# Attention, two feed-forward layers and role-selected adapters with layer normalisation

A Trainium2 kernel in raw Bass, and a series of changes to it. Each change is traced through the code, then its result is given.

The kernel first multiplies projection weights into product blocks, then walks over NT = 8 tiles of 512 tokens through attention and two wide feed-forward layers, and stores the clipped result `z` by batch in DRAM. Most float32 matmul operands are split into a high part by ScalarE and a low part by the vector engine, and `mm3` on the tensor engine adds three products of those parts in PSUM. A last phase takes the batches in pairs of equal role: the sync engine loads each pair into one of four `zs` slots, and a down-projection, a Gelu, an up-projection with residual, and a normalisation with the role's gamma and beta follow. Every engine runs its own instruction stream, and hand-placed semaphore counts order the loads, splits, matmuls and stores.

## The inputs

The reference program's inputs, by name, type and shape:

~~~text
x: float32 [64, 64, 512]
itok_B_17_1546: int32 [64]
itok_B_1_2: int32 [64]
_lenS: int32 [64]
L0_cond_Wq: float32 [512, 512]
L0_cond_Wk: float32 [512, 512]
L0_cond_Wv: float32 [512, 512]
L0_cond_Wp: float32 [512, 512]
L0_cond_bp: float32 [512]
L0_cond_cW1: float32 [512, 2048]
L0_cond_cb1: float32 [2048]
L0_cond_cW2: float32 [2048, 512]
L0_cond_cb2: float32 [512]
L0_cond_mW1: float32 [1024, 2048]
L0_cond_mb1: float32 [2048]
L0_cond_mW2: float32 [2048, 512]
L0_cond_mb2: float32 [512]
L1_cond_W_down: float32 [3, 512, 256]
L1_cond_b_down: float32 [3, 256]
L1_cond_W_up: float32 [3, 256, 512]
L1_cond_b_up: float32 [3, 512]
L1_cond_gamma: float32 [3, 512]
L1_cond_beta: float32 [3, 512]
~~~

## The kernel

This version passes the check below. Parts that the changes do not touch are left out, as marked.

~~~python
from contextlib import ExitStack
import concourse.bass as bass
from concourse import mybir
P = 128
F32 = mybir.dt.float32
F32R = mybir.dt.float32r
I32 = mybir.dt.int32
ALU = mybir.AluOpType
ACT = mybir.ActivationFunctionType
AX_X = mybir.AxisListType.X
B, S, D = 64, 64, 512
H = 4 * D
R, KD = 3, 256
TOK = 512
NT = B * S // TOK
BT = TOK // S
DC = D // P
JH = H // P
NP = TOK // P
SCALE = float(D) ** -0.5
LN_EPS = 1e-5
W1_STAGE, W1_RING, W2_RING = 4, 8, 2
W1_AHEAD = 4
QT, QA, QC, QM = DC, DC, JH, 2 * JH
Q_PRE = QT + QA + QC
Q_ITER = QT + QM + QA + QC
G_PRE = DC + DC + JH
G_ITER = DC + JH + DC + JH
LATE = B - BT
NG = 2 * R
NPAIR = B // 2 + 2 * (R // 2)
NSLOT = 2 * NPAIR
UNROLL = 4
LOOPS = (NPAIR - 3) // UNROLL
CB1, MB1, BP, CB2, MB2 = 0, JH, 2 * JH, 2 * JH + DC, 2 * JH + 2 * DC
NBIAS = 2 * JH + 3 * DC
def program(nc, xT, xk, w1c, w1m, w2c, w2m, wqT, wkT, wvT, wp, bias, target, role,
            wd, wu, bd, bu, gamma, beta, out):
    wa_dram = nc.dram_tensor("wa_blocks", (2 * DC, P, D), F32).ap()
    z_dram = nc.dram_tensor("z_by_batch", (B, P, DC * S), F32).ap()
    ctx = ExitStack()
    with ctx:
        def sb(name, shape, dt=F32, on=ctx):
            return on.enter_context(nc.sbuf_tensor(name, shape, dt))
        def sem(name):
            return ctx.enter_context(nc.semaphore(name))
        def f32(ap):
            return ap.bitcast(F32)
        def hl(name, shape, on=ctx):
            return sb(name + "_hi", shape, F32R, on), sb(name + "_lo", shape, F32R, on)
        bias_sb = sb("bias_sb", [P, NBIAS])
        ident = sb("ident", [P, P])
        iota_p = sb("iota_p", [P, DC])
        iota_f = sb("iota_f", [P, NSLOT])
        ohb = sb("ohb", [P, DC, B])
        first_t = sb("first_t", [1, NPAIR], I32)
        second_t = sb("second_t", [1, NPAIR], I32)
        role_t = sb("role_t", [1, NPAIR], I32)
        brow = sb("brow", [2, R, KD + D], F32R)
        mhalf = sb("mhalf", [P, 1])
        ones2f = sb("ones2f", [2, P])
        ones2 = sb("ones2", [2, P], F32R)
        early = ExitStack()
        x_st = sb("x_st", [P, DC, TOK], on=early)
        x_hl = sb("x_hi_lo", [P, 2, DC, TOK], F32R, early)
        x_hi, x_lo = x_hl[:, 0], x_hl[:, 1]
        xk_st = sb("xk_st", [P, 2, D], on=early)
        xk_hi, xk_lo = hl("xk", [P, D], early)
        t_hi, t_lo = hl("t", [P, DC, TOK], early)
        y_hi, y_lo = hl("y", [P, DC, TOK], early)
        with ExitStack() as tile0:
            role_i = sb("role_i", [B, 1], I32, tile0)
            role_f = sb("role_f", [B, 1], on=tile0)
            batch_f = sb("batch_f", [B, 3], on=tile0)
# ... lines 75 to 77 left out
            ones = sb("ones", [B, B], on=tile0)
            even = sb("even", [B, B // 2], on=tile0)
            flags = sb("flags", [B, B // 2], on=tile0)
            half = sb("half", [B, NG], on=tile0)
            start = sb("start", [B, NG], on=tile0)
            rank_r = sb("rank_r", [B, NG], on=tile0)
            rank = sb("rank", [B, 1], on=tile0)
            slot1 = sb("slot1", [B, NSLOT], on=tile0)
            slots = sb("slots", [1, 3, NPAIR, 2], on=tile0)
            empty = sb("empty", [1, NPAIR, 2], on=tile0)
            fill = sb("fill", [1, 3, NPAIR], on=tile0)
            pick = sb("pick", [1, 3, NPAIR], on=tile0)
            rows_f = sb("rows_f", [R, KD + D], on=tile0)
            rows_hi, rows_lo = hl("rows", [R, KD + D], tile0)
            wv_st = sb("wv_st", [P, DC, D], on=tile0)
        main = ExitStack()
        cf = sb("cf", [P, DC, TOK], on=main)
        zt = sb("zt", [P, 2, TOK], on=main)
        h_hi, h_lo = hl("h", [P, 2, TOK], main)
        w2_hi, w2_lo = hl("w2", [P, W2_RING, D], main)
        w2_st = sb("w2_st", [P, W2_RING, D], on=main)
        w1_st = sb("w1_st", [P, W1_STAGE, D], on=main)
        w1_hi, w1_lo = hl("w1", [P, W1_RING, D], main)
        a_hi, a_lo = hl("a", [P, DC, TOK], main)
        c_hi, c_lo = hl("c", [P, DC, TOK], main)
        xr = sb("xr", [P, DC, TOK], on=main)
# ... lines 104 to 137 left out
        def bank(name):
            return ctx.enter_context(nc.psum_tensor(name, [P, 512], F32))
# ... lines 140 to 143 left out
        def s_parts(bank):
            return bank[:, 0:2 * P].rearrange("p (h n) -> p h n", h=2)
        def pt_part(bank):
            return bank[:, 2 * P:3 * P]
        def y_parts(bank):
            return bank[:].rearrange("p (c h n) -> p c h n", c=2, h=2)
# ... lines 150 to 168 left out
        y_mm, y_sum, y_hi_s, y_lo_s = sem("y_mm"), sem("y_summed"), sem("y_hi_ready"), sem("y_lo_ready")
        cf_s, c_hi_s, c_lo_s = sem("cms_f32"), sem("cms_hi_ready"), sem("cms_lo_ready")
        xr_loaded, xr_sum = sem("xr_loaded"), sem("xr_summed")
        zt_s, z_ready, z_stored = sem("z_unclipped"), sem("z_ready"), sem("z_stored")
        const_in, const_s, pool_c = sem("constants_loaded"), sem("dve_constants"), sem("pool_constants")
        ohb_s, zero_p = sem("onehot_bias"), sem("p_exp_zeroed")
        qk_loaded = [sem(f"wq_wk_loaded{k}") for k in range(DC)]
        wv_loaded, wp_loaded = sem("wv_loaded"), sem("wp_loaded")
        qw_hi, qw_lo = sem("projection_hi"), sem("projection_lo")
        wa_mm, wa_out, wa_stored = sem("product_mm"), sem("product_out"), sem("product_stored")
        sort_in, sort_v, sort_mm, sorted_s = sem("roles_loaded"), sem("sort_vector"), sem("sort_mm"), sem("order_ready")
        l1_loaded, l1_hi, l1_lo = [sem("down_loaded"), sem("up_loaded")], sem("adapter_hi"), sem("adapter_lo")
        rows_loaded = sem("bias_rows_loaded")
        row_hi, row_lo, row_in = sem("bias_row_hi"), sem("bias_row_lo"), sem("bias_row_moved")
        gb_loaded, ones_s, mhalf_s = sem("gamma_beta_loaded"), sem("ones_ready"), sem("minus_half")
        zl = [sem(f"z_loaded{k}") for k in range(4)]
        zh_s, zl_s = sem("z_hi_split"), sem("z_lo_split")
        d_mm, gelu_s, ht_mm, ht_hi_s, ht_lo_s = sem("down_mm"), sem("gelu_done"), sem("ht_mm"), sem("ht_hi_ready"), sem("ht_lo_ready")
        u_mm, st_s, mv_s, ve_s = sem("up_mm"), sem("stats"), sem("mean_var"), sem("var_eps")
        rstd_s, yg_s, yo_s = sem("rstd"), sem("times_gamma"), sem("row_ready")
        a_stored = [sem(f"first_stored{k}") for k in range(UNROLL)]
        b_stored = [sem(f"second_stored{k}") for k in range(UNROLL)]
        zb_rows = zb[:].rearrange("p b c s -> p (b c s)").rearrange("p (k n) -> p k n", k=DC)
        def bcol(col):
            return bias_sb[:, col:col + 1]
        block = ctx.enter_context(nc.Block())
        @block.sync
        def _(sp):
            for k in range(DC):
                sp.dma_start(xr[:, k, :], wqT[:, k, :]).then_inc(qk_loaded[k], 16)
                sp.dma_start(zb_rows[:, k, :], wkT[:, k, :]).then_inc(qk_loaded[k], 16)
            sp.dma_start(x_st[:], xT[0]).then_inc(x0_loaded, 16)
            sp.dma_start(wv_st[:], wvT).then_inc(wv_loaded, 16)
            sp.dma_start(role_i[:], role).then_inc(sort_in, 16)
            sp.dma_start(bias_sb[:], bias).then_inc(const_in, 16)
            sp.dma_start(tgt_i[:], target.to_broadcast([P, B])).then_inc(const_in, 16)
            sp.wait_ge(qw_lo, 2 * DC)
            sp.dma_start(zb_rows, wp).then_inc(wp_loaded, 16)
            sp.wait_ge(row_lo, 1)
            for r in range(R):
                sp.dma_start(f32(brow[0:1, r, :]), f32(rows_hi[r:r + 1, :])).then_inc(row_in, 16)
                sp.dma_start(f32(brow[1:2, r, :]), f32(rows_lo[r:r + 1, :])).then_inc(row_in, 16)
            for k in range(2):
                sp.wait_ge(wa_out, DC * (k + 1))
                sp.dma_start(wa_dram[k * DC:(k + 1) * DC].rearrange("j p n -> p j n"), w1_st[:]).then_inc(wa_stored, 16)
            sp.wait_ge(wa_stored, 32)
            def load_w1(q, k, src, reuse=True):
                if reuse:
                    sp.wait_ge(w1_lo_s, q - (W1_STAGE - 1))
                sp.dma_start(w1_st[:, k % W1_STAGE, :], src).then_inc(w1_loaded[k % W1_STAGE], 16)
            def load_w2(n, k, src, reuse=True):
                if reuse:
                    sp.wait_ge(w2_lo_s, n - (W2_RING - 1))
                sp.dma_start(w2_st[:, k % W2_RING, :], src).then_inc(w2_loaded[k % W2_RING], 16)
            def head(q, n_end, src, w2_last, w2_next):
                for c in range(W1_AHEAD):
                    load_w1(q + c, c, src[c])
                    if w2_last is w2c:
                        load_w2(n_end - 3 + c, JH - 3 + c, w2_last[JH - 3 + c] if c < 3 else w2_next[0])
                    elif c % 2:
                        load_w2(n_end - 1 + c // 2, JH - 1 + c // 2, w2_last[JH - 1] if c == 1 else w2_next[0])
            def body_m(q, n):
                for k in range(W1_AHEAD, QM):
                    load_w1(q + k, k, w1m[k])
                    if k % 2:
                        j = (k - W1_AHEAD) // 2 + 1
                        load_w2(n + j, j, w2m[j])
            def body_c(q, n):
                for k in range(W1_AHEAD, QC):
                    load_w1(q + k, k, w1c[k])
                    load_w2(n + k - 3, k - 3, w2c[k - 3], reuse=not (isinstance(n, int) and k - 3 < W2_RING))
# ... lines 240 to 258 left out
            n_end = n + JH
            def load_z(n, slot):
                for k, table in enumerate((first_t, second_t)):
                    b = sp.value_load(table[0:1, bass.ds(n, 1)], min_val=0, max_val=B - 1)
                    sp.dma_start(zs[:, slot, k, :, :].rearrange("p c s -> p (c s)"),
                                 z_dram[bass.ds(b, 1)].rearrange("o p f -> (o p) f")).then_inc(zl[slot], 16)
            def store_second(n, u):
                b = sp.value_load(second_t[0:1, bass.ds(n, 1)], min_val=0, max_val=B - 1)
                dst = out[bass.ds(b, 1)].rearrange("o s d -> (o s) d")
                sp.wait_ge(a_stored[u % UNROLL], (n - u % UNROLL) * (16 // UNROLL) + 16)
                sp.dma_start(dst, yo[S:2 * S, u % UNROLL, :]).then_inc(b_stored[u % UNROLL], 16)
            sp.wait_ge(sorted_s, 3)
            sp.wait_ge(z_stored, (NT - 1) * 16)
            sp.wait_ge(xr_sum, NT * DC)
            sp.wait_ge(c_lo_s, NT * DC)
            for n in range(4):
                load_z(n, n)
            sp.wait_ge(w1_lo_s, q + QM)
            sp.wait_ge(w2_lo_s, n_end)
            sp.dma_start(gam[:], gamma.to_broadcast([P, R, D])).then_inc(gb_loaded, 16)
            sp.dma_start(bet[:], beta.to_broadcast([P, R, D])).then_inc(gb_loaded, 16)
            for n in range(2):
                sp.wait_ge(zl_s, n + 1)
                load_z(n + 4, n)
            def unit(m, u, load):
                if load:
                    sp.wait_ge(zl_s, m + 3)
                    load_z(m + 6, (u + 2) % 4)
                if not isinstance(m, int) or m:
                    store_second(m - 1, u + UNROLL - 1)
            sp.wait_ge(z_stored, NT * 16)
            unit(0, 0, True)
            sp_loops = (NPAIR - 7) // UNROLL
            with sp.Fori(0, sp_loops) as k:
                for u in range(UNROLL):
                    unit(k * UNROLL + (u + 1), u + 1, True)
            for m in range(sp_loops * UNROLL + 1, NPAIR):
                unit(m, m, m + 6 < NPAIR)
            store_second(NPAIR - 1, NPAIR - 1)
            for u in range(UNROLL):
                sp.wait_ge(b_stored[u], 16 * ((NPAIR - 1 - u) // UNROLL + 1))
        @block.gpsimd
        def _(pool):
            pool.dma_start(rows_f[:, 0:KD], bd).then_inc(rows_loaded, 16)
            pool.dma_start(rows_f[:, KD:KD + D], bu).then_inc(rows_loaded, 16)
            nc.gpsimd.memset(ident[:], 0.0).then_inc(pool_c, 1)
            nc.gpsimd.memset(before[:], 1.0).then_inc(pool_c, 1)
            nc.gpsimd.memset(mhalf[:], -0.5).then_inc(mhalf_s, 1)
            pool.wait_ge(pool_c, 2)
            pool.wait_ge(mhalf_s, 1)
            nc.gpsimd.affine_select(out=ident[:], in_=ident[:], compare_op=ALU.not_equal, fill=1.0,
                                    base=0, pattern=[[-1, P]], channel_multiplier=1).then_inc(pool_c, 1)
            nc.gpsimd.affine_select(out=before[:], in_=before[:], compare_op=ALU.is_gt, fill=0.0,
                                    base=0, pattern=[[1, B]], channel_multiplier=-1).then_inc(pool_c, 1)
            nc.gpsimd.iota(iota_p[:], pattern=[[P, DC]], base=0, channel_multiplier=1,
                           allow_small_or_imprecise_dtypes=True).then_inc(pool_c, 1)
            nc.gpsimd.iota(iota_f[:], pattern=[[1, NSLOT]], base=0, channel_multiplier=0,
# ... lines 316 to 318 left out
            def load_xk(t, p):
                pool.dma_start(xk_st[:, p % 2, :], xk[bass.ds(t * NP + p, 1)].rearrange("o p d -> (o p) d")
                               ).then_inc(xk_loaded[p % 2], 16)
# ... lines 322 to 328 left out
            with pool.Fori(0, NT - 1) as i:
# ... lines 330 to 333 left out
                nxt = (i + 2) % NT
                pool.dma_start(x_st[:], xT[bass.ds(nxt, 1)].rearrange("o p c n -> (o p) c n")).then_inc(x_loaded, 16)
                pool.wait_ge(z_ready, i * DC + DC)
                pool.dma_start(z_dram[bass.ds(i * BT, BT)].rearrange("b p f -> p b f"),
                               zb[:].rearrange("p b c s -> p b (c s)")).then_inc(z_stored, 16)
                pool.wait_ge(z_stored, i * 16 + 16)
                pool.dma_start(xr[:], xT[bass.ds(i + 1, 1)].rearrange("o p c n -> (o p) c n")).then_inc(xr_loaded, 16)
            pool.wait_ge(x_lo_s, (NT + 1) * DC)
            pool.dma_start(l1_st[:], wd.rearrange("p r k n -> p r (k n)")).then_inc(l1_loaded[0], 16)
# ... lines 343 to 345 left out
            pool.dma_start(z_dram[(NT - 1) * BT:NT * BT].rearrange("b p f -> p b f"),
                           zb[:].rearrange("p b c s -> p b (c s)")).then_inc(z_stored, 16)
            def inverse_std(n, slot):
                pool.wait_ge(ve_s, n + 1)
                nc.gpsimd.tensor_tensor(rstd[:, slot:slot + 1], veps[:, slot:slot + 1], mhalf[:],
                                        ALU.pow).then_inc(rstd_s, 1)
            def store_first(n, u):
                b = pool.value_load(first_t[0:1, bass.ds(n, 1)], min_val=0, max_val=B - 1)
                dst = out[bass.ds(b, 1)].rearrange("o s d -> (o s) d")
                pool.wait_ge(yo_s, n + 1)
                pool.dma_start(dst, yo[0:S, u % UNROLL, :]).then_inc(a_stored[u % UNROLL], 16)
# ... lines 357 to 369 left out
        def _(act):
            for k in range(DC):
                act.wait_ge(qk_loaded[k], 32)
                nc.scalar.copy(t_hi[:, k, :], xr[:, k, :]).then_inc(qw_hi, 1)
                nc.scalar.copy(y_hi[:, k, :], zb_rows[:, k, :]).then_inc(qw_hi, 1)
            def product(m):
                act.wait_ge(wa_mm, m + 1)
# ... lines 377 to 382 left out
            def split_w1(q, k):
                if isinstance(q, int) and q < 2 * DC:
                    act.wait_ge(wa_out, DC if q < DC else 2 * DC)
                else:
                    act.wait_ge(w1_loaded[k % W1_STAGE], (q - 2 * DC - k % W1_STAGE) * (16 // W1_STAGE) + 16)
                nc.scalar.copy(w1_hi[:, k % W1_RING, :], w1_st[:, k % W1_STAGE, :]).then_inc(w1_hi_s, 1)
            def split_w2(n, k):
                act.wait_ge(w2_loaded[k % W2_RING], (n - k % W2_RING) * (16 // W2_RING) + 16)
                act.wait_ge(acc_mm, n - 1)
                nc.scalar.copy(w2_hi[:, k % W2_RING, :], w2_st[:, k % W2_RING, :]).then_inc(w2_hi_s, 1)
            def split_x(t, c):
                if isinstance(t, int) and t == 0:
                    act.wait_ge(x0_loaded, 16)
                else:
                    act.wait_ge(x_loaded, t * 16)
                nc.scalar.copy(x_hi[:, c, :], x_st[:, c, :]).then_inc(x_hi_s, 1)
            def softmax(m):
                act.wait_ge(nmx_s, m + 1)
                for k in range(2):
                    r = slice(k * S, (k + 1) * S)
                    ins = nc.scalar.activation(pe_[r, r], s_sb[r, :], ACT.Exp, bias=nmx[r, :], scale=SCALE,
                                               accum_out=rs[r, :])
                ins.then_inc(exp_s, 1)
            def split_xk(m, p):
                act.wait_ge(xk_loaded[p % 2], (m - p % 2) * 8 + 16)
                nc.scalar.copy(xk_hi[:], xk_st[:, p % 2, :]).then_inc(xk_hi_s, 1)
            def split_pt(m, bank):
                act.wait_ge(pt_mm, m + 1)
                nc.scalar.copy(pt_hl[:, 0], pt_part(bank)).then_inc(pt_hi_s, 1)
            def split_y(m, p, h):
                act.wait_ge(y_sum, m * 2 + h + 1)
                nc.scalar.copy(y_hi[:, 2 * h:2 * h + 2, p * P:(p + 1) * P], y_sb[:, 2 * h:2 * h + 2]).then_inc(y_hi_s, 1)
            def attention(m, s):
                p = s // 4
# ... lines 417 to 424 left out
            def stage_a(g, q, pos):
                for c in range(DC):
                    act.wait_ge(h_mm, g + c + 1)
                    nc.scalar.activation(a_hi[:, c, :], hb[c % 2][:], ACT.Identity,
                                         bias=bcol(BP + c)).then_inc(h_hi_s, 1)
                    split_w1(q + c + W1_AHEAD, pos + c + W1_AHEAD)
            def gelu(g, j, col):
                act.wait_ge(h_mm, g + j + 1)
                act.wait_ge(h_lo_s, g + j - 1)
                nc.scalar.activation(h_hi[:, j % 2, :], hb[j % 2][:], ACT.Gelu, bias=bcol(col + j))
                nc.scalar.activation(hf[:, j % 2, :], hb[j % 2][:], ACT.Gelu,
                                     bias=bcol(col + j)).then_inc(h_hi_s, 1)
            def stage_c(g, q, pos, n, x_next):
                for j in range(JH):
                    split_w1(q + j + W1_AHEAD, pos + j + W1_AHEAD)
                    gelu(g, j, CB1)
                    split_w2(n + j + 1, j + 1)
                    if 4 <= j < 4 + DC:
                        split_x(x_next, j - 4)
            def stage_m(g, q, pos, n, pair, last=False):
                for j in range(JH):
                    for k in (2 * j, 2 * j + 1):
# ... lines 447 to 453 left out
                    if last:
                        split_l1(j)
                        if j >= JH - 2:
                            split_z(j - (JH - 2), j - (JH - 2))
            def split_l1(j):
                for load, w, j0 in ((0, wd_hi, 4), (1, wu_hi, 10)):
                    if j0 <= j < j0 + R:
                        act.wait_ge(l1_loaded[load], 16)
                        nc.scalar.copy(w[:, j - j0].rearrange("p k n -> p (k n)"), l1_st[:, j - j0, :]).then_inc(l1_hi, 1)
            def split_z(n, u):
                if isinstance(n, int) and n < 2:
                    act.wait_ge(l1_lo, 2 * R)
                slot = u % 4
                act.wait_ge(zl[slot], (n - slot) * 8 + 32)
                src = zs[:, slot].rearrange("p k c s -> p c k s")
                nc.scalar.copy(z_hi[:, u % 2].rearrange("p c (k s) -> p c k s", k=2), src)
                nc.scalar.copy(zf[:, slot].rearrange("p c (k s) -> p c k s", k=2), src).then_inc(zh_s, 1)
            def cms_hi(t):
                for c in range(DC):
                    act.wait_ge(cf_s, t * DC + c + 1)
                    nc.scalar.copy(c_hi[:, c, :], cf[:, c, :]).then_inc(c_hi_s, 1)
            for c in range(DC):
                split_x(0, c)
            for m in (1, 3):
                product(m)
            for k in range(DC):
                split_w1(k, k)
            act.wait_ge(wv_loaded, 16)
            for c in range(DC):
                act.wait_ge(h_mm, c + 1)
                nc.scalar.copy(t_hi[:, c, :], hb[c % 2][:]).then_inc(h_hi_s, 1)
                if c == 0:
                    act.wait_ge(wp_loaded, 16)
                nc.scalar.copy(a_hi[:, c, :], wv_st[:, c, :]).then_inc(qw_hi, 1)
                nc.scalar.copy(c_hi[:, c, :], zb_rows[:, c, :]).then_inc(qw_hi, 1)
            act.wait_ge(zero_p, 1)
            softmax(0)
# ... lines 491 to 507 left out
            act.wait_ge(w2_loaded[0], 16)
            nc.scalar.copy(w2_hi[:, 0, :], w2_st[:, 0, :]).then_inc(w2_hi_s, 1)
            for j in range(JH):
                split_w1(QT + QA + j + W1_AHEAD, j + W1_AHEAD)
                gelu(2 * DC, j, CB1)
                if j == 0:
                    act.wait_ge(w2_loaded[1], 16)
                    nc.scalar.copy(w2_hi[:, 1, :], w2_st[:, 1, :]).then_inc(w2_hi_s, 1)
                else:
                    split_w2(j + 1, j + 1)
                if 4 <= j < 4 + DC:
                    split_x(1, j - 4)
            with act.Fori(0, NT - 1) as i:
# ... lines 521 to 523 left out
                for c in range(DC):
                    for e in ((), (0, 1), (2,), (3,))[c]:
                        act.wait_ge(cf_s, i * DC + e + 1)
                        nc.scalar.copy(c_hi[:, e, :], cf[:, e, :]).then_inc(c_hi_s, 1)
                    act.wait_ge(h_mm, g + c + 1)
                    nc.scalar.copy(t_hi[:, c, :], hb[c % 2][:]).then_inc(h_hi_s, 1)
                    split_w1(q + c + W1_AHEAD, c + W1_AHEAD)
                stage_m(g + DC, q + QT, QT, n, i * NP + NP)
# ... lines 532 to 535 left out
            stage_m(g, q, 0, n, None, last=True)
            def gelu_pair(n, slot):
                act.wait_ge(d_mm, n + 1)
                nc.scalar.activation(hs[:, slot, :], d_ps[slot][:, 0:KD], ACT.Gelu).then_inc(gelu_s, 1)
            def unit(n, u, z, d):
                act.wait_ge(ht_mm, n + 1)
                nc.scalar.copy(ht_hi[:, u % 2, :], ht_ps[u % 2][:, 0:KD]).then_inc(ht_hi_s, 1)
                if z:
                    split_z(n + 2, u + 2)
                if d:
                    gelu_pair(n + 1, (u + 1) % 2)
# ... lines 547 to 555 left out
        def _(dve):
# ... lines 557 to 559 left out
            def split_projection(n, lo, hi, src):
                dve.wait_ge(qw_hi, n + 1)
                nc.vector.tensor_tensor(lo, src, f32(hi), ALU.subtract).then_inc(qw_lo, 1)
# ... lines 563 to 568 left out
            def product(k):
                dve.wait_ge(wa_mm, k + 1)
                nc.vector.tensor_copy(w1_st[:, :, k * P:(k + 1) * P],
                                      acc[k][:].rearrange("p (j n) -> p j n", j=DC)).then_inc(wa_out, 1)
            def onehot_bias():
                dve.wait_ge(const_in, 32)
                nc.vector.tensor_copy(tgt_f[:], tgt_i[:]).then_inc(const_s, 1)
                dve.wait_ge(const_s, 2)
                for c in range(DC):
                    nc.vector.tensor_scalar(ohb[:, c, :], tgt_f[:], iota_p[:, c:c + 1], bcol(CB2 + c),
                                            ALU.is_equal, ALU.add).then_inc(ohb_s, 1)
            did = [0]
            def link(ins):
                did[0] += 1
                ins.then_inc(sort_v, 1)
                dve.wait_ge(sort_v, did[0])
# ... lines 585 to 619 left out
            def split_w1(q, k):
                dve.wait_ge(w1_hi_s, q + 1)
                nc.vector.tensor_tensor(w1_lo[:, k % W1_RING, :], w1_st[:, k % W1_STAGE, :],
                                        f32(w1_hi[:, k % W1_RING, :]), ALU.subtract).then_inc(w1_lo_s, 1)
            def split_w2(n, k):
                dve.wait_ge(w2_hi_s, n + 1)
                nc.vector.tensor_tensor(w2_lo[:, k % W2_RING, :], w2_st[:, k % W2_RING, :],
                                        f32(w2_hi[:, k % W2_RING, :]), ALU.subtract).then_inc(w2_lo_s, 1)
            def split_x(t, c):
                dve.wait_ge(x_hi_s, t * DC + c + 1)
                nc.vector.tensor_tensor(x_lo[:, c, :], x_st[:, c, :], f32(x_hi[:, c, :]),
                                        ALU.subtract).then_inc(x_lo_s, 1)
# ... lines 632 to 642 left out
            def normalise_p(m):
                dve.wait_ge(exp_s, m + 1)
                nc.vector.reciprocal(rinv[:], rs[:]).then_inc(rinv_s, 1)
                dve.wait_ge(rinv_s, m + 1)
                nc.vector.tensor_scalar(pn[:], pe_[:], rinv[:], None, ALU.mult).then_inc(pn_s, 1)
            def split_xk(m, p):
                dve.wait_ge(xk_hi_s, m + 1)
                nc.vector.tensor_tensor(xk_lo[:], xk_st[:, p % 2, :], f32(xk_hi[:]),
                                        ALU.subtract).then_inc(xk_lo_s, 1)
            def split_pt(m, bank):
                dve.wait_ge(pt_hi_s, m + 1)
                nc.vector.tensor_tensor(pt_hl[:, 1], pt_part(bank), f32(pt_hl[:, 0]), ALU.subtract).then_inc(pt_lo_s, 1)
            def sum_y(m, h, bank):
                dve.wait_ge(y_mm, m * 2 + h + 1)
                nc.vector.reduce_sum(y_sb[:, 2 * h:2 * h + 2], y_parts(bank).rearrange("p c h n -> p c n h"),
                                     AX_X).then_inc(y_sum, 1)
            def split_y(m, p, h):
                dve.wait_ge(y_hi_s, m * 2 + h + 1)
                half = (slice(None), slice(2 * h, 2 * h + 2), slice(p * P, (p + 1) * P))
                nc.vector.tensor_tensor(y_lo[half], y_sb[:, 2 * h:2 * h + 2], f32(y_hi[half]),
                                        ALU.subtract).then_inc(y_lo_s, 1)
            def attention(m, s):
                p = s // 4
# ... lines 666 to 675 left out
            def t_lo_half(g, c):
                dve.wait_ge(h_hi_s, g + c + 1)
                nc.vector.tensor_tensor(t_lo[:, c, :], hb[c % 2][:], f32(t_hi[:, c, :]),
                                        ALU.subtract).then_inc(h_lo_s, 1)
            def stage_a(g, q, pos, between=None):
                for c in range(DC):
                    dve.wait_ge(h_hi_s, g + c + 1)
                    nc.vector.scalar_tensor_tensor(out=a_lo[:, c, :], in0=hb[c % 2][:], scalar=bcol(BP + c),
                                                   in1=f32(a_hi[:, c, :]), op0=ALU.add,
                                                   op1=ALU.subtract).then_inc(h_lo_s, 1)
                    split_w1(q + c + W1_AHEAD, pos + c + W1_AHEAD)
                    if between:
                        between(c)
            def h_lo_half(g, j):
                dve.wait_ge(h_hi_s, g + j + 1)
                nc.vector.tensor_tensor(h_lo[:, j % 2, :], hf[:, j % 2, :], f32(h_hi[:, j % 2, :]),
                                        ALU.subtract).then_inc(h_lo_s, 1)
            def stage_c(g, q, pos, n, x_next, more={}, t=None):
                for j in range(JH):
# ... lines 695 to 704 left out
                    if j in more:
                        more[j]()
            def stage_m(g, q, pos, n, t, pair, last=False):
                for j in range(JH):
                    for k in (2 * j, 2 * j + 1):
# ... lines 710 to 722 left out
                        if j >= JH - 2:
                            split_z(j - (JH - 2), j - (JH - 2))
            def split_l1(j):
                for w_hi, w_lo, j0, at in ((wd_hi, wd_lo, 4, 0), (wu_hi, wu_lo, 10, R)):
                    if j0 <= j < j0 + R:
                        r = j - j0
                        dve.wait_ge(l1_hi, at + r + 1)
                        nc.vector.tensor_tensor(w_lo[:, r].rearrange("p k n -> p (k n)"), l1_st[:, r, :],
                                                f32(w_hi[:, r]).rearrange("p k n -> p (k n)"),
                                                ALU.subtract).then_inc(l1_lo, 1)
            def split_z(n, u):
                dve.wait_ge(zh_s, n + 1)
                nc.vector.tensor_tensor(z_lo[:, u % 2], zf[:, u % 4], f32(z_hi[:, u % 2]), ALU.subtract).then_inc(zl_s, 1)
            def batches(ap):
                return ap.rearrange("p (b s) -> p b s", s=S)
            def cms_f32(t, c, n_end):
                if c == 0:
                    dve.wait_ge(acc_mm, n_end)
                oh = ohb[:, c, bass.ds(t * BT, BT)]
                nc.vector.tensor_tensor(batches(cf[:, c, :]), batches(acc[c][:]),
                                        oh.unsqueeze(2).to_broadcast([P, BT, S]),
                                        ALU.add).then_inc(cf_s, 1)
            def add_x(t, c):
                dve.wait_ge(cf_s, t * DC + c + 1)
                dve.wait_ge(xr_loaded, t * 16 + 16)
                nc.vector.tensor_tensor(xr[:, c, :], xr[:, c, :], cf[:, c, :], ALU.add).then_inc(xr_sum, 1)
            def cms_lo(t, c):
                dve.wait_ge(c_hi_s, t * DC + c + 1)
                nc.vector.tensor_tensor(c_lo[:, c, :], cf[:, c, :], f32(c_hi[:, c, :]),
                                        ALU.subtract).then_inc(c_lo_s, 1)
            def z_sum(t, c, n_end):
                if c == 0:
# ... lines 755 to 757 left out
                    dve.wait_ge(z_ready, t * DC + c - 1)
                nc.vector.scalar_tensor_tensor(out=zt[:, c % 2, :], in0=acc[c][:], scalar=bcol(MB2 + c),
                                               in1=xr[:, c, :], op0=ALU.add, op1=ALU.add).then_inc(zt_s, 1)
            def z_clip(t, c):
                dve.wait_ge(zt_s, t * DC + c + 1)
                nc.vector.tensor_scalar(zb[:, :, c, :], batches(zt[:, c % 2, :]), 0.0, 1.0,
                                        ALU.max, ALU.min).then_inc(z_ready, 1)
            def z_chunk(t, c, n_end):
                z_sum(t, c, n_end)
                z_clip(t, c)
            for c in range(DC):
                split_x(0, c)
            dve.wait_ge(rows_loaded, 32)
            nc.vector.tensor_copy(rows_hi[:], rows_f[:]).then_inc(row_hi, 1)
            dve.wait_ge(row_hi, 1)
            nc.vector.tensor_tensor(rows_lo[:], rows_f[:], f32(rows_hi[:]), ALU.subtract).then_inc(row_lo, 1)
            for m in (0, 2):
                product(m)
            for k in range(DC):
                split_w1(k, k)
            for c in range(DC):
                t_lo_half(0, c)
                split_projection(2 * DC + 2 * c, a_lo[:, c, :], a_hi[:, c, :], wv_st[:, c, :])
                split_projection(2 * DC + 2 * c + 1, c_lo[:, c, :], c_hi[:, c, :], zb_rows[:, c, :])
            row_max(0, s_banks0[0])
# ... lines 783 to 827 left out
                def z_between(c):
                    if c in (1, 2):
                        z_chunk(i, c - 1, n + JH)
                    if c == DC - 1:
                        z_sum(i, DC - 2, n + JH)
                        z_sum(i, DC - 1, n + JH)
# ... lines 834 to 844 left out
            def stats(n, u):
                dve.wait_ge(u_mm, n + 1)
                nc.vector.bn_stats(st6[:], u_ps[u % 4][:]).then_inc(st_s, 1)
            def moments(n, slot):
                nc.vector.bn_aggr(mv[:, slot], st6[:]).then_inc(mv_s, 1)
                dve.wait_ge(mv_s, n + 1)
                nc.vector.tensor_scalar(veps[:, slot:slot + 1], mv[:, slot, 1:2], LN_EPS, None, ALU.add).then_inc(ve_s, 1)
            def of_role(table, r):
                return table[:, bass.ds(r, 1), :].rearrange("p o d -> p (o d)")
            def centre(n, u, r):
                nc.vector.scalar_tensor_tensor(out=yg[:, u % 2, :], in0=u_ps[u % 4][:], scalar=mv[:, u % 2, 0:1],
                                               in1=of_role(gam, r), op0=ALU.subtract, op1=ALU.mult).then_inc(yg_s, 1)
            def scale_shift(n, u, r, reuse):
                if reuse:
                    dve.wait_ge(b_stored[u % 4], (n - u % 4) * (16 // UNROLL))
                dve.wait_ge(yg_s, n + 1)
                dve.wait_ge(rstd_s, n + 1)
                nc.vector.scalar_tensor_tensor(out=yo[:, u % 4, :], in0=yg[:, u % 2, :], scalar=rstd[:, u % 2:u % 2 + 1],
                                               in1=of_role(bet, r), op0=ALU.mult, op1=ALU.add).then_inc(yo_s, 1)
            def unit(n, u, z, tail, reuse):
                if tail:
                    r = dve.value_load(role_t[0:1, bass.ds(n - 1, 1)], min_val=0, max_val=R - 1)
                    stats(n - 1, u - 1)
                    dve.wait_ge(st_s, n)
                dve.wait_ge(ht_hi_s, n + 1)
                nc.vector.tensor_tensor(ht_lo[:, u % 2, :], ht_ps[u % 2][:, 0:KD], f32(ht_hi[:, u % 2, :]),
                                        ALU.subtract).then_inc(ht_lo_s, 1)
                if tail:
                    moments(n - 1, (u - 1) % 2)
                    centre(n - 1, u - 1, r)
                if z:
                    split_z(n + 2, u + 2)
                if tail:
                    scale_shift(n - 1, u - 1, r, reuse)
# ... lines 879 to 900 left out
        def _(pe):
            def mm3(ps, w, x, first, last):
                nc.tensor.matmul(ps, w[0], x[0], start=first, stop=False)
                nc.tensor.matmul(ps, w[0], x[1], start=False, stop=False)
                return nc.tensor.matmul(ps, w[1], x[0], start=False, stop=last)
            def chunk(pair, k, cols):
                return [half[:, k, cols] for half in pair]
            ALL = slice(0, TOK)
            def w1_block(k, c):
                cols = slice(c * P, (c + 1) * P)
                return w1_hi[:, k % W1_RING, cols], w1_lo[:, k % W1_RING, cols]
            def product_rows(m, k, lhs, rhs):
                rows = slice(m * P, (m + 1) * P)
                ins = mm3(acc[m][:], chunk(lhs, k, rows), chunk(rhs, k, ALL), k == 0, k == DC - 1)
                if k == DC - 1:
                    ins.then_inc(wa_mm, 1)
# ... lines 917 to 923 left out
            def sort_counts():
                pe.wait_ge(sort_v, 8)
                nc.tensor.matmul(y_bank[0:B, 0:NG], before[:], onehot[:], start=True, stop=True).then_inc(sort_mm, 1)
                nc.tensor.matmul(y_bank[0:B, NG:2 * NG], ones[:], onehot[:], start=True, stop=True).then_inc(sort_mm, 1)
            def sort_gather():
                pe.wait_ge(sort_v, 8 + 2 * NG + 1 + (NG - 1) + 4)
                for v in range(3):
                    ins = nc.tensor.matmul(y_bank[0:1, 64 + v * NSLOT:64 + (v + 1) * NSLOT], batch_f[:, v:v + 1],
                                           slot1[:], start=True, stop=True)
                ins.then_inc(sort_mm, 1)
# ... lines 934 to 975 left out
            def turn_p(m, bank):
                pe.wait_ge(pn_s, m + 1)
                nc.tensor.transpose(pt_part(bank), pn[:], ident[:]).then_inc(pt_mm, 1)
# ... lines 979 to 1004 left out
            def stage_c(g, free, more={}):
                for j in range(JH):
                    half_step(0, j % 2, j, (a_hi, a_lo), True, True, g if j == 0 else None)
                    if j:
                        second_layer(g + j, j - 1, free if j == 1 else None)
                    if j in more:
                        more[j]()
            def stage_m(g, pos, t, pair, flush=None):
                pe.wait_ge(h_lo_s, g - 1)
                half_step(pos, 0, 0, (a_hi, a_lo), True, False)
# ... lines 1015 to 1075 left out
            second_layer(g + JH, JH - 1)
            pe.wait_ge(l1_lo, 2 * R)
            pe.wait_ge(ones_s, 2)
            pe.wait_ge(row_in, 2 * R * 16)
            def pair_role(n):
                return pe.value_load(role_t[0:1, bass.ds(n, 1)], min_val=0, max_val=R - 1)
            def rows(ap, r):
                return ap[:, bass.ds(r, 1)].rearrange("p o n -> p (o n)")
            def down(n, u):
                r = pair_role(n)
                pe.wait_ge(zl_s, n + 1)
                ps = d_ps[u % 2][:, 0:KD]
                nc.tensor.matmul(ps, ones2[:], rows(brow[:, :, 0:KD], r), start=True, stop=False)
                for k in range(DC):
                    w = [rows(half[:, :, k, :], r) for half in (wd_hi, wd_lo)]
                    ins = mm3(ps, (z_hi[:, u % 2, k, :], z_lo[:, u % 2, k, :]), w, False, k == DC - 1)
                ins.then_inc(d_mm, 1)
            def turn(n, u):
                r = pair_role(n)
                pe.wait_ge(gelu_s, n + 1)
                for k in range(KD // P):
                    ins = nc.tensor.transpose(ht_ps[u % 2][:, k * P:(k + 1) * P], hs[:, u % 2, k * P:(k + 1) * P],
                                              ident[:])
                ins.then_inc(ht_mm, 1)
                ps = u_ps[u % 4]
                if isinstance(n, int) and n < 4:
                    pe.wait_ge(zt_s, (NT - 1) * DC + n + 1)
                else:
                    pe.wait_ge(yg_s, n - 3)
                nc.tensor.matmul(ps[:], ones2[:], rows(brow[:, :, KD:KD + D], r), start=True, stop=False)
                for k in range(DC):
                    nc.tensor.matmul(ps[:, k * P:(k + 1) * P], zf[:, u % 4, k, :], ident[:], start=False,
                                     stop=False, is_transpose=True)
                return r
            def up(n, u, r):
                pe.wait_ge(ht_lo_s, n + 1)
                for k in range(KD // P):
                    w = [rows(half[:, :, k, :], r) for half in (wu_hi, wu_lo)]
                    cols = slice(k * P, (k + 1) * P)
                    ins = mm3(u_ps[u % 4][:], (ht_hi[:, u % 2, cols], ht_lo[:, u % 2, cols]), w, False,
                              k == KD // P - 1)
                ins.then_inc(u_mm, 1)
            def unit(n, u, d):
                r = turn(n, u)
                if d:
                    down(n + 1, u + 1)
                up(n, u, r)
# ... lines 1123 to 1131 left out
def kernel(**inputs):
# ... lines 1133 to 1135 left out
    a = {k.removeprefix("L0_cond_").removeprefix("L1_cond_"): np.asarray(v) for k, v in inputs.items()}
    def rows(w):
        return w.reshape(-1, P, w.shape[-1]).transpose(1, 0, 2)
    def blocks(w):
        k, n = w.shape
        return w.reshape(k // D, DC, P, n // P, P).transpose(3, 0, 2, 1, 4).reshape(-1, P, D)
# ... lines 1142 to 1165 left out
    args = [nc.dram_tensor(n, v.shape, mybir.dt.from_np(v.dtype), kind="ExternalInput").ap() for n, v in arrays.items()]
    out = nc.dram_tensor("out", (B, S, D), F32, kind="ExternalOutput").ap()
# ... lines 1168 to 1171 left out
~~~

## The check

Each version is built for the chip and then run in the instruction-level simulator with its race detector on. The run must end, and the outputs must be finite and agree with the reference within bounds. A version can fail by a data race (a PSUM bank conflict among them), a semaphore race, a deadlock, NaN or inf, wrong values, a read of memory that it has not written, or a refusal by the build. The simulator fills memory that was never written with NaN and refuses most reads of bytes that still belong to an earlier tile.

## Change 1, to the kernel above

~~~diff
--- before.py
+++ after.py
@@ -767,7 +767,7 @@
                 z_clip(t, c)
             for c in range(DC):
                 split_x(0, c)
-            dve.wait_ge(rows_loaded, 32)
+            dve.wait_ge(rows_loaded, 16)
             nc.vector.tensor_copy(rows_hi[:], rows_f[:]).then_inc(row_hi, 1)
             dve.wait_ge(row_hi, 1)
             nc.vector.tensor_tensor(rows_lo[:], rows_f[:], f32(rows_hi[:]), ALU.subtract).then_inc(row_lo, 1)
~~~

The change lowers from 32 to 16 the count of `rows_loaded` for which the vector engine waits before it copies `rows_f` into `rows_hi`. Two things are to be checked: whether the count awaited shows that both loads into `rows_f` have landed in full, and whether the subtraction into `rows_lo` reads the same `rows_f` values that were copied into `rows_hi`.

`pool.dma_start(rows_f[:, 0:KD], bd).then_inc(rows_loaded, 16)` and `pool.dma_start(rows_f[:, KD:KD + D], bu).then_inc(rows_loaded, 16)` are issued one behind the other with no wait between them. They fill columns 0 to 255 and 256 to 767 of `rows_f` and together raise `rows_loaded` to 32.

The Trainium skill's DMA page states that a DMA's 16 is made of single increments from engines that finish independently, and that nothing orders two DMAs across those engines. A count of 16 can therefore come from the first load or from a mixture of both. `dve.wait_ge(rows_loaded, 16)` proves neither load complete, and `nc.vector.tensor_copy(rows_hi[:], rows_f[:])` reads all 768 columns.

`dve.wait_ge(row_hi, 1)` places the subtraction after the copy, but no line places the loads before either. Where columns land between the two reads, `rows_lo` becomes the new value minus the high part of the old one. The wait can be met by more than one increment, so the read is not ordered.

Verdict: it fails with a semaphore race.

Result: the version failed with a semaphore race.

~~~text
SemaphoreRace: DVE (I-2924) waits for semaphore $168 bias_rows_loaded >= 16, which can be met by Pool (I-1298) (incremented it to 16) and also by Pool (I-1299) (incremented it to 32): on hardware the wait may pass after either.
~~~

## Change 2, to the kernel above

This one passes the check and is taken as given; a later change starts from it.

~~~diff
--- before.py
+++ after.py
@@ -178,11 +178,11 @@
         wa_mm, wa_out, wa_stored = sem("product_mm"), sem("product_out"), sem("product_stored")
         sort_in, sort_v, sort_mm, sorted_s = sem("roles_loaded"), sem("sort_vector"), sem("sort_mm"), sem("order_ready")
         l1_loaded, l1_hi, l1_lo = [sem("down_loaded"), sem("up_loaded")], sem("adapter_hi"), sem("adapter_lo")
-        rows_loaded = sem("bias_rows_loaded")
+        rows_loaded, brow_zero, bu_loaded = sem("bias_rows_loaded"), sem("bias_rows_zeroed"), sem("up_bias_loaded")
         row_hi, row_lo, row_in = sem("bias_row_hi"), sem("bias_row_lo"), sem("bias_row_moved")
         gb_loaded, ones_s, mhalf_s = sem("gamma_beta_loaded"), sem("ones_ready"), sem("minus_half")
         zl = [sem(f"z_loaded{k}") for k in range(4)]
-        zh_s, zl_s = sem("z_hi_split"), sem("z_lo_split")
+        zh_s, zl_s, zf_s = sem("z_hi_split"), sem("z_lo_split"), sem("z_plus_bias")
         d_mm, gelu_s, ht_mm, ht_hi_s, ht_lo_s = sem("down_mm"), sem("gelu_done"), sem("ht_mm"), sem("ht_hi_ready"), sem("ht_lo_ready")
         u_mm, st_s, mv_s, ve_s = sem("up_mm"), sem("stats"), sem("mean_var"), sem("var_eps")
         rstd_s, yg_s, yo_s = sem("rstd"), sem("times_gamma"), sem("row_ready")
~~~

## Change 3, on top of change 2

This one passes the check and is taken as given; later changes start from it.

~~~diff
--- before.py
+++ after.py
@@ -56,10 +56,11 @@
         first_t = sb("first_t", [1, NPAIR], I32)
         second_t = sb("second_t", [1, NPAIR], I32)
         role_t = sb("role_t", [1, NPAIR], I32)
-        brow = sb("brow", [2, R, KD + D], F32R)
+        brow = sb("brow", [P, R, KD], F32R)
+        bucol = sb("bucol", [P, R, DC])
         mhalf = sb("mhalf", [P, 1])
-        ones2f = sb("ones2f", [2, P])
-        ones2 = sb("ones2", [2, P], F32R)
+        ones2f = sb("ones2f", [P, P])
+        ones2 = sb("ones2", [P, P], F32R)
         early = ExitStack()
         x_st = sb("x_st", [P, DC, TOK], on=early)
         x_hl = sb("x_hi_lo", [P, 2, DC, TOK], F32R, early)
@@ -87,8 +88,8 @@
             empty = sb("empty", [1, NPAIR, 2], on=tile0)
             fill = sb("fill", [1, 3, NPAIR], on=tile0)
             pick = sb("pick", [1, 3, NPAIR], on=tile0)
-            rows_f = sb("rows_f", [R, KD + D], on=tile0)
-            rows_hi, rows_lo = hl("rows", [R, KD + D], tile0)
+            rows_f = sb("rows_f", [R, KD], on=tile0)
+            rows_hi, rows_lo = hl("rows", [R, KD], tile0)
             wv_st = sb("wv_st", [P, DC, D], on=tile0)
         main = ExitStack()
         cf = sb("cf", [P, DC, TOK], on=main)
@@ -201,6 +202,9 @@
             sp.dma_start(wv_st[:], wvT).then_inc(wv_loaded, 16)
             sp.dma_start(role_i[:], role).then_inc(sort_in, 16)
             sp.dma_start(bias_sb[:], bias).then_inc(const_in, 16)
+            with nc.allow_non_contiguous_dma("a table of 12 columns, once"):
+                for r in range(R):
+                    sp.dma_start(bucol[:, r, :], bu[0, r].rearrange("(c p) -> p c", p=P)).then_inc(bu_loaded, 16)
             sp.dma_start(tgt_i[:], target.to_broadcast([P, B])).then_inc(const_in, 16)
             sp.wait_ge(qw_lo, 2 * DC)
             sp.dma_start(zb_rows, wp).then_inc(wp_loaded, 16)
@@ -279,10 +283,12 @@
             sp.dma_start(bet[:], beta.to_broadcast([P, R, D])).then_inc(gb_loaded, 16)
             for n in range(2):
                 sp.wait_ge(zl_s, n + 1)
+                sp.wait_ge(zf_s, n + 1)
                 load_z(n + 4, n)
             def unit(m, u, load):
                 if load:
                     sp.wait_ge(zl_s, m + 3)
+                    sp.wait_ge(zf_s, m + 3)
                     load_z(m + 6, (u + 2) % 4)
                 if not isinstance(m, int) or m:
                     store_second(m - 1, u + UNROLL - 1)
@@ -300,7 +306,7 @@
         @block.gpsimd
         def _(pool):
             pool.dma_start(rows_f[:, 0:KD], bd).then_inc(rows_loaded, 16)
-            pool.dma_start(rows_f[:, KD:KD + D], bu).then_inc(rows_loaded, 16)
+            nc.gpsimd.memset(f32(brow[:]), 0.0).then_inc(brow_zero, 1)
             nc.gpsimd.memset(ident[:], 0.0).then_inc(pool_c, 1)
             nc.gpsimd.memset(before[:], 1.0).then_inc(pool_c, 1)
             nc.gpsimd.memset(mhalf[:], -0.5).then_inc(mhalf_s, 1)
@@ -463,11 +469,17 @@
             def split_z(n, u):
                 if isinstance(n, int) and n < 2:
                     act.wait_ge(l1_lo, 2 * R)
+                    act.wait_ge(bu_loaded, 16 * R)
+                    act.wait_ge(sorted_s, 3)
                 slot = u % 4
                 act.wait_ge(zl[slot], (n - slot) * 8 + 32)
                 src = zs[:, slot].rearrange("p k c s -> p c k s")
-                nc.scalar.copy(z_hi[:, u % 2].rearrange("p c (k s) -> p c k s", k=2), src)
-                nc.scalar.copy(zf[:, slot].rearrange("p c (k s) -> p c k s", k=2), src).then_inc(zh_s, 1)
+                nc.scalar.copy(z_hi[:, u % 2].rearrange("p c (k s) -> p c k s", k=2), src).then_inc(zh_s, 1)
+                r = act.value_load(role_t[0:1, bass.ds(n, 1)], min_val=0, max_val=R - 1)
+                for c in range(DC):
+                    ins = nc.scalar.activation(zf[:, slot, c, :].rearrange("p (k s) -> p k s", k=2), src[:, c],
+                                               ACT.Identity, bias=bucol[:, bass.ds(r, 1), c])
+                ins.then_inc(zf_s, 1)
             def cms_hi(t):
                 for c in range(DC):
                     act.wait_ge(cf_s, t * DC + c + 1)
@@ -732,7 +744,11 @@
                                                 ALU.subtract).then_inc(l1_lo, 1)
             def split_z(n, u):
                 dve.wait_ge(zh_s, n + 1)
-                nc.vector.tensor_tensor(z_lo[:, u % 2], zf[:, u % 4], f32(z_hi[:, u % 2]), ALU.subtract).then_inc(zl_s, 1)
+                pair = (slice(None), u % 2)
+                nc.vector.tensor_tensor(z_lo[pair].rearrange("p c (k s) -> p c k s", k=2),
+                                        zs[:, u % 4].rearrange("p k c s -> p c k s"),
+                                        f32(z_hi[pair]).rearrange("p c (k s) -> p c k s", k=2),
+                                        ALU.subtract).then_inc(zl_s, 1)
             def batches(ap):
                 return ap.rearrange("p (b s) -> p b s", s=S)
             def cms_f32(t, c, n_end):
@@ -767,7 +783,7 @@
                 z_clip(t, c)
             for c in range(DC):
                 split_x(0, c)
-            dve.wait_ge(rows_loaded, 32)
+            dve.wait_ge(rows_loaded, 16)
             nc.vector.tensor_copy(rows_hi[:], rows_f[:]).then_inc(row_hi, 1)
             dve.wait_ge(row_hi, 1)
             nc.vector.tensor_tensor(rows_lo[:], rows_f[:], f32(rows_hi[:]), ALU.subtract).then_inc(row_lo, 1)
@@ -1085,7 +1101,7 @@
                 r = pair_role(n)
                 pe.wait_ge(zl_s, n + 1)
                 ps = d_ps[u % 2][:, 0:KD]
-                nc.tensor.matmul(ps, ones2[:], rows(brow[:, :, 0:KD], r), start=True, stop=False)
+                nc.tensor.matmul(ps, ones2[:], rows(brow[:], r), start=True, stop=False)
                 for k in range(DC):
                     w = [rows(half[:, :, k, :], r) for half in (wd_hi, wd_lo)]
                     ins = mm3(ps, (z_hi[:, u % 2, k, :], z_lo[:, u % 2, k, :]), w, False, k == DC - 1)
@@ -1102,9 +1118,9 @@
                     pe.wait_ge(zt_s, (NT - 1) * DC + n + 1)
                 else:
                     pe.wait_ge(yg_s, n - 3)
-                nc.tensor.matmul(ps[:], ones2[:], rows(brow[:, :, KD:KD + D], r), start=True, stop=False)
+                pe.wait_ge(zf_s, n + 1)
                 for k in range(DC):
-                    nc.tensor.matmul(ps[:, k * P:(k + 1) * P], zf[:, u % 4, k, :], ident[:], start=False,
+                    nc.tensor.matmul(ps[:, k * P:(k + 1) * P], zf[:, u % 4, k, :], ident[:], start=k == 0,
                                      stop=False, is_transpose=True)
                 return r
             def up(n, u, r):
~~~

## Change 4, on top of change 3

~~~diff
--- before.py
+++ after.py
@@ -209,6 +209,7 @@
             sp.wait_ge(qw_lo, 2 * DC)
             sp.dma_start(zb_rows, wp).then_inc(wp_loaded, 16)
             sp.wait_ge(row_lo, 1)
+            sp.wait_ge(brow_zero, 1)
             for r in range(R):
                 sp.dma_start(f32(brow[0:1, r, :]), f32(rows_hi[r:r + 1, :])).then_inc(row_in, 16)
                 sp.dma_start(f32(brow[1:2, r, :]), f32(rows_lo[r:r + 1, :])).then_inc(row_in, 16)
@@ -283,12 +284,10 @@
             sp.dma_start(bet[:], beta.to_broadcast([P, R, D])).then_inc(gb_loaded, 16)
             for n in range(2):
                 sp.wait_ge(zl_s, n + 1)
-                sp.wait_ge(zf_s, n + 1)
                 load_z(n + 4, n)
             def unit(m, u, load):
                 if load:
                     sp.wait_ge(zl_s, m + 3)
-                    sp.wait_ge(zf_s, m + 3)
                     load_z(m + 6, (u + 2) % 4)
                 if not isinstance(m, int) or m:
                     store_second(m - 1, u + UNROLL - 1)
~~~

The change adds a wait on `brow_zero` before the DMAs into `brow` and removes both waits on `zf_s` that stood before `load_z`. Two things are to be checked: whether the `memset` of `brow` is complete before those DMAs write, and whether every read of a `zs` slot, ScalarE's activations into `zf` included, is complete before `load_z` refills that slot.

`nc.gpsimd.memset(f32(brow[:]), 0.0).then_inc(brow_zero, 1)` carries its increment on the memset itself, and the Trainium skill's PSUM page states that such an increment fires on completion. `sp.wait_ge(brow_zero, 1)` now stands before the DMAs into `brow[0:1, r, :]` and `brow[1:2, r, :]`. The zeroing is complete before they write.

ScalarE's `split_z` reads `zs[:, slot]` five times: once in the copy into `z_hi`, which raises `zh_s`, then in four activations into `zf`, of which the last raises `zf_s`. The vector engine's `split_z` waits for `zh_s`, subtracts, and raises `zl_s`. So `zl_s` at n + 1 covers the copy and the subtraction of pair n, and none of its activations.

At n = 0 the sync engine passes `sp.wait_ge(zl_s, n + 1)` with a count of 1 and issues `load_z(4, 0)` into slot 0. The activations of pair 0 can still be reading that slot. In `unit`, `zl_s` at m + 3 leaves pair m + 2 open in the same manner. The refill races with the reads.

Verdict: it fails with a data race.

Result: the version failed with a data race.

~~~text
RaceCondition: Single-core race (core 0)
WRITE(zs) without proper synchronization with prior op READ(zs) which is Activation instruction #1568, but this WRITE is only synchronized with Activation instructions through #1567. The current op is SDMA packets on HWDGE queue of SP (qSPDynamicHW) engines 0,1,2,3,4,5,6,7,8,9,10,11,12,13,14,15 (#731 on engine 0).
Prior Instruction I-2816 : ACT Activation out=[dt.float32@zf_set:[[2048, 128], [1, 128]]] in=[dt.float32@zs_set:[[2048, 128], [256, 2], [1, 64]], dt.float32@bucol_set:R[Activation_tmp_2814][[12, 128], [4, 1]], 1, 0] func=ActivationFunctionType.Identity 
[cut]
~~~

## Change 5, on top of change 3

~~~diff
--- before.py
+++ after.py
@@ -209,6 +209,7 @@
             sp.wait_ge(qw_lo, 2 * DC)
             sp.dma_start(zb_rows, wp).then_inc(wp_loaded, 16)
             sp.wait_ge(row_lo, 1)
+            sp.wait_ge(brow_zero, 1)
             for r in range(R):
                 sp.dma_start(f32(brow[0:1, r, :]), f32(rows_hi[r:r + 1, :])).then_inc(row_in, 16)
                 sp.dma_start(f32(brow[1:2, r, :]), f32(rows_lo[r:r + 1, :])).then_inc(row_in, 16)
@@ -283,7 +284,6 @@
             sp.dma_start(bet[:], beta.to_broadcast([P, R, D])).then_inc(gb_loaded, 16)
             for n in range(2):
                 sp.wait_ge(zl_s, n + 1)
-                sp.wait_ge(zf_s, n + 1)
                 load_z(n + 4, n)
             def unit(m, u, load):
                 if load:
~~~

The change adds a wait on `brow_zero` before the DMAs into `brow` and removes the `zf_s` wait from the loop that loads pairs 4 and 5, keeping the one in `unit`. Two things are to be checked: whether ScalarE's reads of `zs` slots 0 and 1 are complete before that loop refills them, and whether the zeroing of `brow` precedes the DMAs into it.

For pair 0, ScalarE copies `zs[:, 0]` into `z_hi` and raises `zh_s` to 1. Behind that copy stand a `value_load` and four activations, which read the same slot as `src[:, c]`; only the last of them raises `zf_s`. The vector engine needs just `dve.wait_ge(zh_s, n + 1)` to subtract and raise `zl_s` to 1.

The sync engine's loop now holds only `sp.wait_ge(zl_s, n + 1)` before `load_z(n + 4, n)`. At n = 0 it proceeds on `zl_s` = 1 and overwrites slot 0 with pair 4, while the activations of pair 0 may be unfinished. At n = 1 slot 1 has the same gap for pair 1. The remaining `sp.wait_ge(zf_s, m + 3)` in `unit` is reached after both refills are issued, so it protects neither.

At the other place, `brow_zero` is raised by the memset of `brow`, and `sp.wait_ge(brow_zero, 1)` precedes the six DMAs into `brow`; that order holds. The refill of slot 0 is a data race with ScalarE's reads.

Verdict: it fails with a data race.

Result: the version failed with a data race.

~~~text
RaceCondition: Single-core race (core 0)
WRITE(zs) without proper synchronization with prior op READ(zs) which is Activation instruction #1568, but this WRITE is only synchronized with Activation instructions through #1567. The current op is SDMA packets on HWDGE queue of SP (qSPDynamicHW) engines 0,1,2,3,4,5,6,7,8,9,10,11,12,13,14,15 (#731 on engine 0).
Prior Instruction I-2824 : ACT Activation out=[dt.float32@zf_set:[[2048, 128], [1, 128]]] in=[dt.float32@zs_set:[[2048, 128], [256, 2], [1, 64]], dt.float32@bucol_set:R[Activation_tmp_2822][[12, 128], [4, 1]], 1, 0] func=ActivationFunctionType.Identity 
[cut]
~~~

## Change 6, on top of change 3

~~~diff
--- before.py
+++ after.py
@@ -209,6 +209,7 @@
             sp.wait_ge(qw_lo, 2 * DC)
             sp.dma_start(zb_rows, wp).then_inc(wp_loaded, 16)
             sp.wait_ge(row_lo, 1)
+            sp.wait_ge(brow_zero, 1)
             for r in range(R):
                 sp.dma_start(f32(brow[0:1, r, :]), f32(rows_hi[r:r + 1, :])).then_inc(row_in, 16)
                 sp.dma_start(f32(brow[1:2, r, :]), f32(rows_lo[r:r + 1, :])).then_inc(row_in, 16)
@@ -744,11 +745,7 @@
                                                 ALU.subtract).then_inc(l1_lo, 1)
             def split_z(n, u):
                 dve.wait_ge(zh_s, n + 1)
-                pair = (slice(None), u % 2)
-                nc.vector.tensor_tensor(z_lo[pair].rearrange("p c (k s) -> p c k s", k=2),
-                                        zs[:, u % 4].rearrange("p k c s -> p c k s"),
-                                        f32(z_hi[pair]).rearrange("p c (k s) -> p c k s", k=2),
-                                        ALU.subtract).then_inc(zl_s, 1)
+                nc.vector.tensor_tensor(z_lo[:, u % 2], zf[:, u % 4], f32(z_hi[:, u % 2]), ALU.subtract).then_inc(zl_s, 1)
             def batches(ap):
                 return ap.rearrange("p (b s) -> p b s", s=S)
             def cms_f32(t, c, n_end):
@@ -783,7 +780,7 @@
                 z_clip(t, c)
             for c in range(DC):
                 split_x(0, c)
-            dve.wait_ge(rows_loaded, 16)
+            dve.wait_ge(rows_loaded, 32)
             nc.vector.tensor_copy(rows_hi[:], rows_f[:]).then_inc(row_hi, 1)
             dve.wait_ge(row_hi, 1)
             nc.vector.tensor_tensor(rows_lo[:], rows_f[:], f32(rows_hi[:]), ALU.subtract).then_inc(row_lo, 1)
~~~

The change adds a wait on `brow_zero` before the DMAs into `brow`, makes the vector engine's `split_z` subtract from `zf`, and raises the `rows_loaded` wait to 32. Two things are to be checked: whether `zf` is written, and holds the value whose high part is `z_hi`, when `z_lo` is computed, and whether the increments of `rows_loaded` reach the count awaited.

ScalarE raises `zh_s` on the copy into `z_hi`; the activations that write `zf` come after it and signal through `zf_s`. The vector engine's `split_z` waits for `zh_s` alone, so it can read `zf` before it is written. When written, `zf` holds z plus `bucol`, which is not the value that `z_hi` was taken from. This place is faulty, but `split_z` is first reached in the final `stage_m`, far behind the wait at the other place.

`rows_loaded` is raised by one line, `pool.dma_start(rows_f[:, 0:KD], bd).then_inc(rows_loaded, 16)`; the load of `bu` into `rows_f` is gone from the version it starts from. The count ends at 16, and `dve.wait_ge(rows_loaded, 32)` never passes.

The vector engine is then held before `row_lo` and before its `product(0)` and `product(2)`. The sync engine stays at `sp.wait_ge(row_lo, 1)`. ScalarE's `split_w1(0, 0)` asks for `wa_out` at `DC` = 4, which needs those two products. Nothing further adds to `rows_loaded`, so the kernel deadlocks.

Verdict: it deadlocks.

Result: the version deadlocked.

~~~text
DeadlockException: Deadlock detected!
simulate(): machine quiescent with 56 timeline(s) still parked — deadlock:
  core 0 I-1330: parked on SemWait { wait: SyncWait { sync_type: semaphore, id: 121, ant_name: Some("xk_lo_split"), wait_mode: sem_ge_imm, wait_value: Some(1), wait_reg: None }, receive_overhead_ns: 8 }
  core 0 I-1590: parked on SemWait { wait: SyncWait { sync_type: semaphore, id: 158, ant_name: Some("product_out"), wait_mode: sem_ge_imm, wait_value: Some(4), wait_reg: None }, receive_overhead_ns: 8 }
  core 0 I-1592: parked on DeviceAcquire { device: Engine { engine: Activation, component: WAIT_STAGE }, role: OTHER, parts: DeviceParts { mask: 65535, mode: 0 } }
  core 0 I-1594: parked on DeviceAcquire { device: Engine { engine: Activation, component: WAIT_STAGE }, role: OTHER, parts: DeviceParts { mask: 65535, mode: 0 } }
[cut]
~~~
